# A change to a kernel

A Trainium2 kernel in raw Bass. Each change is traced through the code before it is run; then its result is given, and at the end why.

## The inputs

From the reference program:

~~~python
kernel_name = 'mk_audio_tower_d2_tok_audfeat1024_r4_19f706'
~~~

The reference program's inputs, by name, type and shape:

~~~text
x: float32 [64, 256, 32]
L0_tok_W: float32 [256, 512]
L0_tok_b: float32 [256]
L0_tok_gamma: float32 [256]
L0_tok_beta: float32 [256]
L0_attn_w_qkv: float32 [256, 3072]
L0_attn_w_gates: float32 [256, 16]
L0_attn_w_out: float32 [1024, 256]
L0_ffn_weight: float32 [256, 256]
L0_ffn_aux_weight1: float32 [256, 256]
L0_ffn_aux_weight2: float32 [256, 256]
L0_ffn_bias: float32 [256]
L1_attn_W_qkv: float32 [256, 768]
L1_attn_b_qkv: float32 [768]
L1_attn_W_proj: float32 [256, 256]
L1_attn_b_proj: float32 [256]
L1_ffn_w_gate: float32 [704, 256]
L1_ffn_w_up: float32 [704, 256]
L1_ffn_w_down: float32 [256, 704]
~~~

## The kernel

This version passes the check below. Parts that the changes do not touch are left out, as marked.

~~~python
import numpy as np
import concourse.bass as bass
from concourse import mybir
from contextlib import ExitStack
FP32 = mybir.dt.float32
FP32R = mybir.dt.float32r
BF16 = mybir.dt.bfloat16
U32 = mybir.dt.uint32
ALU = mybir.AluOpType
ACT = mybir.ActivationFunctionType
AX = mybir.AxisListType
P = 128
TOKENS, D = 1024, 256
PAIR = 2 * P
# ... lines 15 to 20 left out
INNER = H0 * DH0
# ... lines 22 to 37 left out
ORDER = {e: order.split() for e, order in {
# ... lines 39 to 55 left out
    "act": """
        turn_tok xT0.0 tables split_qkv3 split_qkv0 split_b xT1.0 split_qkv2 split_qkv1 split_qkv4 split_qkv5
# ... lines 58 to 90 left out
    "pool": """
# ... lines 92 to 94 left out
        ln3_0.1 bias_0.1 tok0.3 tokln0.3 ln3_1.1 bias_1.1 tok1.3 tokln1.3 ln4_0.1 ln4_1.1 ln2_0.2 ones.3
        ln3_0.2 bias_0.2 ln2_1.2 ln2_0.3 ln3_1.2 bias_1.2 ln2_1.3 ln3_0.3 bias_0.3 ln3_1.3 bias_1.3 ln4_0.2
        ln4_1.2 ln4_0.3 ln4_1.3""",
    "sp": """
        load.2 load.3 store_0.0 store_1.0 store_0.1 store_1.1 store_0.2 store_0.3 store_1.2 store_1.3""",
}.items()}
def constants():
# ... lines 102 to 105 left out
    at, other = tok % 32, np.arange(32)[None, :]
    fenwick = np.where((at // SEQ == other // SEQ) & np.isin(at - other, REACH), 0.0, MASKED)
    parity = np.concatenate([tok // DH1 % 2 == e for e in range(2)], 1)
    pick = (tok % 32 == 0) & (tok < 64) & (col >= 0)
    return np.concatenate([ident, causal, fenwick, parity, pick], 1).astype(np.float32)
CONST_COLS = P + 32 + 32 + 2 + P
class Ring:
    def __init__(self, psum, banks, full, free, uses):
        self.psum, self.full_sem, self.free_sem, self.at = psum, full, free, {}
# ... lines 115 to 126 left out
    def filled(self, i, use):
# ... lines 128 to 144 left out
        last = {}
        for use in uses:
            b, k = self.at[use, i]
            last[b] = max(k, last.get(b, 0))
        for b, k in last.items():
            eng.wait_ge(self.full_sem[b], k + 1)
class Steps:
    def __init__(self, eng, sem):
        self.eng, self.sem, self.n = eng, sem, 0
    def done(self, ins):
        ins.then_inc(self.sem, 1)
        self.n += 1
        return ins
    def wait(self):
        self.eng.wait_ge(self.sem, self.n)
def program(nc, x, tok_w, tok_b, tok_gamma, tok_beta, w_qkv, w_gates, w_out, ff_w, ff_a1, ff_a2,
            ff_b, w1_qkv, b1_qkv, w1_proj, b1_proj, w_gate, w_up, w_down, consts, out):
    ctx = ExitStack()
    with ctx:
        def sb(name, shape, dt=FP32):
            return ctx.enter_context(nc.sbuf_tensor(name, shape, dt))
        def sem(name):
            return ctx.enter_context(nc.semaphore(name))
        def floats(buffers):
            return sum(int(np.prod(s[1:])) for _, s, _ in buffers)
        def sharing(*lists):
            made = []
            for buffers in lists:
                with ExitStack() as scope:
                    made += [scope.enter_context(nc.sbuf_tensor(name, shape, dt)) for name, shape, dt in buffers]
            longest = max(lists, key=floats)
            sb("of_" + longest[0][0], [P, floats(longest)])
            return made
        cst = sb("cst", [P, CONST_COLS])
        o = 0
        ident = cst[:, o:o + P]; o += P
# ... lines 181 to 191 stand in the diff
        minus_half = sb("minus_half", [P, 1])
        tokw_h = sb("tokw_hi", [P, PATCH // P, D], FP32R)
        tokw_l = sb("tokw_lo", [P, PATCH // P, D], FP32R)
        def lists(s):
            small = [(f"{k}{s}", shape, dt) for k, shape, dt in (
                ("n_", [P, 2, D], FP32), ("nT_", [P, 2, KC, P], FP32))]
            hidden = [[(f"s1_{s}{j}", [P, H1, 32], FP32), (f"qk1T{s}{j}", [P, 2, 8, 32], FP32),
                       (f"k1s{s}{j}", [P, 8, 2, 32], FP32), (f"mx{s}{j}", [P, H1], FP32),
                       (f"den1{s}{j}", [P, H1], FP32)] for j in range(2)]
            quant = [[(f"hh{s}{j}", [P, FF], FP32), (f"qm{s}{j}", [P, FF], FP32)] for j in range(2)]
            ff = [[(f"ff_u{s}{j}", [P, D], FP32)] for j in range(2)]
            tanh = [[(f"tg{s}{j}", [P, FF], FP32)] for j in range(2)]
            turned = [[(f"hT{s}{j}", [P, FC, P], FP32)] for j in range(2)]
            return small, hidden, quant, ff, tanh, turned
        class Second:
            pass
        def second(s, scope_lists):
            made = {}
            small, hidden, quant, ff, tanh, turned = scope_lists
            for b, shape, dt in small:
                made[b] = sb(b, shape, dt)
            for j in range(2):
                for a, c in ((hidden, quant),):
                    for b, t in zip([q[0] for q in a[j] + c[j]], sharing(a[j], c[j])):
                        made[b] = t
                for b, t in zip([q[0] for q in ff[j] + tanh[j] + turned[j]], sharing(ff[j], tanh[j], turned[j])):
                    made[b] = t
            return made
        with ExitStack() as under:
            wqkv_raw = under.enter_context(nc.sbuf_tensor("wqkv_raw", [P, KC, QKVG], FP32))
        last_lo = []
        outer = ctx
        with ExitStack() as ctx:
            made_b = second("b", lists("b"))
        ctx = outer
        wqkv_l = sb("wqkv_lo", [P, KC, QKVG], FP32R)
# ... lines 228 to 249 left out
        bias_raw, qkT = sharing([("bias_raw", [P, 5 * D], FP32)], [("qkT", [P, 2 * INNER // P, PAIR], FP32)])
# ... lines 251 to 284 left out
            return res[:, i % SLOTS, j, :]
        def kept(i):
            return i - 1 if i and which(i) == which(i - 1) else -1
        psum = ctx.enter_context(nc.psum_tensor("psum", [P, 8, 512], FP32))
        att = psum[:, 2:5, :]
        full = [sem(f"bank{b}_full") for b in range(8)]
        free = [sem(f"bank{b}_free") for b in range(8)]
        first_uses = {**{f"xT{j}": [f"xT{j}"] for j in range(2)}, **{f"tok{j}": [f"tok{j}"] for j in range(2)},
                      "aT": ["aT"], **{f"qk{m}": [f"qk{m}"] for m in range(8)},
                      **{f"v{j}{g}": [f"v{j}{g}"] for j in range(2) for g in range(3)},
                      **{f"s{j}": [f"s{j}0", f"s{j}1"] for j in range(2)},
                      **{f"oT{j}": [f"oT{j}0", f"oT{j}1"] for j in range(2)},
                      **{f"out{j}": [f"out{j}"] for j in range(2)}}
        second_uses = {f"{u}_{j}": [f"{u}_{j}"] for j in range(2)
                       for u in ("nT", "ffn", "bT", "sc1", "mx1", "o1T", "proj", "yT", "down")}
        for j in range(2):
            second_uses[f"qkv1_{j}"] = [f"qk1_{j}", f"val1_{j}"]
            second_uses.update({f"g{g}_{j}": [f"g{g}_{j}", f"u{g}_{j}"] for g in range(2)})
            second_uses[f"hT_{j}"] = [f"hT0_{j}", f"hT1_{j}"]
        prep_uses = {"turn_tok": ["tok_w0", "tok_w1"], "turn_ff": ["ffwT"], "join_ff1": ["c1T"], "join_ff2": ["ffc"],
                     **{f"turn_{w}{k}": [f"wgu{m}{k}{r}" for r in range(2)]
                        for m, w in enumerate(("gate", "up")) for k in range(KC)},
                     "turn_down": ["wdn0", "wdn1", "wdn2"]}
        def split_name(token):
            s, _, i = token.partition(".")
            return s, int(i or 0)
        def uses(table, wanted):
            return [(u, i) for s, i in map(split_name, ORDER["pe"]) if s in table and wanted(s, i) for u in table[s]]
        ring1 = Ring(psum, (0, 1), full, free, uses(first_uses, lambda s, i: True))
        early = Ring(psum, (5, 6, 7), full, free, uses({**prep_uses, **second_uses},
                                                       lambda s, i: s in prep_uses or not which(i)))
        late = Ring(psum, (2, 3, 4), full, free, uses(second_uses, lambda s, i: which(i)))
        prep = early
        def ring2(i):
            return late if which(i) else early
        ld = {k: sem("loaded_" + k) for k in
# ... lines 321 to 327 stand in the diff
        bias_hi = {k: sem("high_" + k) for k in ("tokb", "biases")}
        bias_lo = {k: sem("low_" + k) for k in ("tokb", "biases")}
        prep_hi = {k: sem("high_" + k) for k in ("tok_w", "gate0", "gate1", "up0", "up1")}
        w_scaled = sem("w_scaled")
        w_divided = sem("w_divided")
        w_masked = sem("w_masked")
        w_magic = sem("w_magic")
        w_rounding = sem("w_rounding")
        w_quantised = sem("w_quantised")
        x_hi = sem("x_hi")
        a_hi = sem("a_hi")
        LN = [f"{k}_{j}" for k in range(5) for j in range(2)]
        var_ready = {k: sem("var_ready" + k) for k in LN}
        rstd_ready = {k: sem("rstd_ready" + k) for k in LN}
        n_ready = {k: sem("n_ready" + k) for k in LN}
        h_ready = [sem(f"h_ready{j}") for j in range(2)]
        dve_steps = sem("dve_steps")
        masked = sem("masked")
        exp_done = sem("exp_done")
        mix_done = sem("mix_done")
        o_ready = sem("o_ready")
        b_hi, y_hi, h2_ready, h2_biased, k1_spread, exp1_done, p1_ready, y_ready, tg_ready, hq_ready, stored = (
            [sem(f"{k}{j}") for j in range(2)] for k in
            ("b_hi", "y_hi", "h2_ready", "h2_biased", "k1_spread", "exp1_done", "p1_ready", "y_ready", "tg_ready",
             "hq_ready", "stored"))
        x_v = x.rearrange("(i j p) f -> i p j f", j=2, p=P)
        out_v = out.rearrange("(i j p) f -> i p j f", j=2, p=P)
        def run(e, stages):
            for token in ORDER[e]:
                s, i = split_name(token)
                stages[s](i)
        def cut(k, w):
            a, b = PARTS[k]
            return w[:, :, a:b]
        split_parts = {k: [cut(k, w) for w in (wqkv_h, wqkv_l, wqkv_raw)] for k in PARTS}
        split_parts["w1"] = w1_h[:, :, :], w1_l[:, :, :], w1_raw[:, :, :]
        FP4_PARTS = ([("gate", wgu_raw[:, 0, 2 * g:2 * g + 2, :].rearrange("p c n -> p (c n)")) for g in range(3)]
                     + [("up", wgu_raw[:, 1, 2 * g:2 * g + 2, :].rearrange("p c n -> p (c n)")) for g in range(3)]
                     + [("down", wdn_raw[:, c, :]) for c in range(KC)])
        def fp4_buffers(n_):
            v = FP4_PARTS[n_][1]
            w = v.shape[1]
            s_ = wq_s[n_ % 2]
            return v, wq_n[n_ % 2][:, 0:w], wq_m[:, 0:w], s_[:, 0, 0:w // BLOCK], s_[:, 1, 0:w // BLOCK]
        def in_blocks(v):
            return v.rearrange("p (b e) -> p b e", e=BLOCK)
        def over_blocks(s_):
            return s_.unsqueeze(2).broadcast_to([s_.shape[0], s_.shape[1], BLOCK])
        block = ctx.enter_context(nc.Block())
        @block.sync
        def _(sp):
            def load_w(k, dst, src, **kw):
                sp.dma_start(dst, src, **kw).then_inc(ld[k], 16)
            def part(k):
                a, b = PARTS[k]
                b = min(b, 3 * INNER)
                load_w(k, wqkv_raw[:, :, a:b], w_qkv[:, a:b].rearrange("(c p) n -> p c n", p=P))
                if k == "qkv5":
                    load_w(k, wqkv_raw[:, :, b:QKVG], w_gates.rearrange("(c p) n -> p c n", p=P))
            def load(i):
                if i:
                    ring1.made(sp, i - 1, "xT0", "xT1")
                sp.dma_start(x_in[:, :, :], x_v[i]).then_inc(x_loaded, 16)
            def store(j):
                def stage(i):
                    ring2(i).read_out(sp, i, f"down_{j}")
                    sp.dma_start(out_v[i][:, j, :], res_(i, j)).then_inc(stored[j], 16)
                return stage
# ... lines 396 to 408 stand in the diff
            part("qkv5")
            whole = FF // P
            for m, (k, v) in enumerate((("gate", w_gate), ("up", w_up))):
                load_w(k, wgu_raw[:, m, 0:whole, :], v[0:whole * P, :].rearrange("(c p) n -> p c n", p=P))
                load_w(k, wgu_raw[0:FF - whole * P, m, whole, :], v[whole * P:FF, :])
                if m == 0:
                    for n_, w in enumerate((ff_w, ff_a1, ff_a2)):
                        load_w("ffw", ffw_raw[:, n_], w.rearrange("(c p) n -> p c n", p=P))
            load_w("down", wdn_raw[:, :, :], w_down.rearrange("(c p) n -> p c n", p=P))
            load_w("w1", w1_raw[:, :, :], w1_qkv.rearrange("(c p) n -> p c n", p=P))
            load_w("wproj", wproj_s[:, :, :], w1_proj.rearrange("(c p) n -> p c n", p=P))
            load(1)
            prep.made(sp, 0, "ffwT", "c1T", "ffc")
            load_w("wout", wout_s[:, :, :], w_out.rearrange("(c p) n -> p c n", p=P))
            run("sp", {"load": load, "store_0": store(0), "store_1": store(1)})
            for j in range(2):
                sp.wait_ge(stored[j], 16 * PASSES)
        @block.gpsimd
        def _(pool):
            nc.gpsimd.memset(minus_half[:, :], -0.5).then_inc(filled["minus_half"], 1)
            pool.wait_ge(filled["minus_half"], 1)
            nc.gpsimd.memset(wgu_raw[FF % P:P, :, FC - 1, :], 0.0).then_inc(filled["raw_rows"], 1)
            pool.wait_ge(filled["raw_rows"], 1)
            nc.gpsimd.memset(v_aug[:, :, :, DH0:DH0 + 1], 1.0).then_inc(filled["ones"], 1)
            nc.gpsimd.memset(v1_a[:, :, :, DH1:DH1 + 1], 1.0).then_inc(filled["ones"], 1)
            def power(k, j):
                def stage(i):
                    s = which(i)
                    pool.wait_ge(var_ready[f"{k}_{j}"], i + 1)
                    nc.gpsimd.tensor_tensor(ln_rs[:, s, k, j:j + 1], ln_ve[:, s, k, j:j + 1], minus_half[:, :],
                                            ALU.pow).then_inc(rstd_ready[f"{k}_{j}"], 1)
                return stage
            def bias_h2(j):
                def stage(i):
                    pool.wait_ge(n_ready[f"3_{j}"], i + 1)
                    if i == 0:
                        pool.wait_ge(ld["rows"], 16 * 3)
                    nc.gpsimd.tensor_tensor(res_(i, j), res_(i, j), bp_r, ALU.add).then_inc(h2_biased[j], 1)
                return stage
            def fp4_divide(n_):
                def stage(i):
                    v, xn, m_, scale, inv = fp4_buffers(n_)
                    pool.wait_ge(w_scaled, n_ + 1)
                    nc.gpsimd.tensor_tensor(in_blocks(xn), in_blocks(v), over_blocks(inv),
                                            ALU.mult).then_inc(w_divided, 1)
                return stage
            def fp4_round(n_):
                def stage(i):
                    v, xn, m_, scale, inv = fp4_buffers(n_)
                    pool.wait_ge(w_magic, n_ + 1)
                    nc.gpsimd.tensor_tensor(xn, xn, m_, ALU.add).then_inc(w_rounding, 1)
                    pool.wait_ge(w_rounding, 2 * n_ + 1)
                    nc.gpsimd.tensor_tensor(xn, xn, m_, ALU.subtract).then_inc(w_rounding, 1)
                    pool.wait_ge(w_rounding, 2 * n_ + 2)
                    nc.gpsimd.tensor_tensor(in_blocks(v), in_blocks(xn), over_blocks(scale),
                                            ALU.mult).then_inc(w_quantised, 1)
                return stage
            def ones_b(i):
                ring1.made(pool, i, *[f"qk{m}" for m in range(8)], *[f"v{j}{g}" for j in range(2) for g in range(3)])
                nc.gpsimd.memset(v1_b[:, :, :, DH1:DH1 + 1], 1.0).then_inc(filled["ones_b"], 1)
            run("pool", {**{f"tok{j}": power(0, j) for j in range(2)}, **{f"tokln{j}": power(1, j) for j in range(2)},
                         **{f"ln{k}_{j}": power(k, j) for k in (2, 3, 4) for j in range(2)},
                         "bias_0": bias_h2(0), "bias_1": bias_h2(1), "ones": ones_b,
                         **{f"divide{n_}": fp4_divide(n_) for n_ in range(8)},
                         **{f"round{n_}": fp4_round(n_) for n_ in range(8)}})
        @block.scalar
        def _(act):
            def copy(dst, src):
                return nc.scalar.activation(dst, src, ACT.Copy)
            def split(k):
                def stage(i):
                    hi, _, raw = split_parts[k]
                    act.wait_ge(ld[k], 32 if k == "qkv5" else 16)
                    copy(hi, raw).then_inc(w_hi[k], 1)
# ... lines 483 to 495 stand in the diff
                    b = prep.ready(act, 0, f"tok_w{c}")
                    copy(tokw_h[:, 2 * c:2 * c + 2, :], b.rearrange("p (k n) -> p k n", k=2)).then_inc(
                        prep_hi["tok_w"], 1)
            def out_of_psum(use, dst, after=()):
                def stage(i):
                    prep.made(act, 0, *after)
                    b = prep.ready(act, 0, use)
                    copy(dst, b.rearrange("p (k n) -> p k n", k=KC)).then_inc(prep.emptied(0, use), 1)
                return stage
            def turn_gu(m, w, k):
                def stage(i):
                    for r in range(2):
                        cols = 512 if r == 0 else FF - 512
                        b = prep.ready(act, 0, f"wgu{m}{k}{r}")
                        copy(wgu_h[:, k, m, 512 * r:512 * r + cols], b[:, 0:cols]).then_inc(prep_hi[f"{w}{k}"], 1)
                return stage
            def turn_down(i):
                for g in range(3):
                    b = prep.ready(act, 0, f"wdn{g}").rearrange("p (k n) -> p k n", k=2)
                    if g < 2:
                        copy(wdn[:, 2 * g:2 * g + 2, :], b).then_inc(prep.emptied(0, f"wdn{g}"), 1)
                    else:
                        copy(wdn[:, 4, :], b[:, 0, :])
                        copy(wdn[0:64, 5, :], b[0:64, 1, :]).then_inc(prep.emptied(0, f"wdn{g}"), 1)
            def xT(j):
                def stage(i):
                    ring1.made(act, i if j else i - 1, f"tok{1 - j}")
                    b = ring1.ready(act, i, f"xT{j}")
                    copy(xT_hi[:, :, :], b.rearrange("p (k t) -> p k t", t=P)).then_inc(x_hi, 1)
                return stage
            ON_A = [f"qk{m}" for m in range(8)] + [f"v{j}{g}" for j in range(2) for g in range(3)]
            def aT(i):
                ring1.made(act, i - 1, *ON_A)
                b = ring1.ready(act, i, "aT")
                copy(aT_hi[:, :, :], b.rearrange("p (k t) -> p k t", k=KC)).then_inc(a_hi, 1)
            def qk(m):
                def stage(i):
                    if i == 0:
                        act.wait_ge(bias_lo["tokb"], 1)
                        act.wait_ge(bias_lo["biases"], 1)
                    ring1.made(act, i - 1, "s00", "s01", "s10", "s11")
                    b = ring1.ready(act, i, f"qk{m}")
                    copy(qkT[:, 2 * m:2 * m + 2, :],
                         b.rearrange("p (k t) -> p k t", k=2)).then_inc(ring1.emptied(i, f"qk{m}"), 1)
                return stage
            def v(j, g):
                def stage(i):
                    heads = V_COLS[g][1]
                    act.wait_ge(filled["ones"], 2)
# ... lines 545 to 547 left out
                    last = copy(v_aug[:, j, 6 * g:6 * g + heads, 0:DH0],
# ... lines 549 to 574 left out
            def oT_(j):
                def stage(i):
                    ring1.made(act, i if j else i - 1, f"out{1 - j}")
                    for g in range(2):
                        b = ring1.ready(act, i, f"oT{j}{g}")
                        copy(oT[:, 4 * g:4 * g + 4, :],
                             b.rearrange("p (k t) -> p k t", t=P)).then_inc(ring1.emptied(i, f"oT{j}{g}"), 1)
                return stage
            def copy_out(use, j, after):
                def stage(i):
                    ring2(i).made(act, kept(i), *after)
                    b = ring2(i).ready(act, i, f"{use}_{j}")
                    copy(of("nT_", i)[:, j], b[:, 0:D].rearrange("p (k t) -> p k t", k=KC)).then_inc(
# ... lines 588 to 596 left out
            def high(use, ready, j, after):
                def stage(i):
                    ring2(i).made(act, kept(i), *after)
                    b = ring2(i).ready(act, i, f"{use}_{j}")
                    copy(bT_hi[which(i)][:, :, j * P:(j + 1) * P],
# ... lines 602 to 611 left out
            def val1(j):
                def stage(i):
                    if which(i):
                        act.wait_ge(filled["ones_b"], 1)
                    ring2(i).made(act, kept(i), f"mx1_{j}")
                    b = ring2(i).ready(act, i, f"val1_{j}")
                    copy(v1[which(i)][:, j, :, 0:DH1], b[:, 0:D].rearrange("p (h d) -> p h d", d=DH1)).then_inc(
                        ring2(i).emptied(i, f"val1_{j}"), 1)
                return stage
            def exp1(j):
                def stage(i):
                    ring2(i).read_out(act, i, f"sc1_{j}")
                    s1 = of("s1_", i, j)
                    nc.scalar.activation(s1[:, :, :], s1[:, :, :], ACT.Exp, scale=DH1 ** -0.5).then_inc(exp1_done[j], 1)
                return stage
            def gate(j, g):
                def stage(i):
                    b = ring2(i).ready(act, i, f"g{g}_{j}")
                    nc.scalar.activation(of("tg", i, j)[:, g * HALF:(g + 1) * HALF], b[:, 0:HALF], ACT.Tanh,
                                         scale=0.5).then_inc(tg_ready[j], 1)
                return stage
            def down(j):
                def stage(i):
                    hT = of("hT", i, j)
                    b = ring2(i).ready(act, i, f"hT0_{j}").rearrange("p (k t) -> p k t", t=P)
                    copy(hT[:, 0:4, :], b).then_inc(ring2(i).emptied(i, f"hT0_{j}"), 1)
                    b = ring2(i).ready(act, i, f"hT1_{j}").rearrange("p (k t) -> p k t", t=P)
                    copy(hT[:, 4, :], b[:, 0, :])
                    copy(hT[0:FF % P, 5, :], b[0:FF % P, 1, :]).then_inc(ring2(i).emptied(i, f"hT1_{j}"), 1)
                return stage
            run("act", {
                **{f"xT{j}": xT(j) for j in range(2)}, "aT": aT, **{f"qk{m}": qk(m) for m in range(8)},
                **{f"v{j}{g}": v(j, g) for j in range(2) for g in range(3)},
                "s0": tanh(0), "s1": tanh(1), "e0": exp(0), "e1": exp(1), "oT0": oT_(0), "oT1": oT_(1),
                **{"split_" + k: split(k) for k in DIRECT}, "turn_tok": turn_tok, "tables": tables, "split_b": split_b,
                "turn_ff": out_of_psum("ffwT", ffwT[:, :, :]),
                "join_ff1": out_of_psum("c1T", c1T[:, :, :], ("tok_w0", "tok_w1")),
                "join_ff2": out_of_psum("ffc", ffc[:, :, :]),
                **{f"turn_{w}{k}": turn_gu(m, w, k) for m, w in enumerate(("gate", "up")) for k in range(KC)},
                "turn_down": turn_down,
                **{s + f"_{j}": f for j in range(2) for s, f in (
                    ("nT", copy_out("nT", j, (f"proj_{j}",))), ("ffn", ffn(j)),
                    ("bT", high("bT", b_hi, j, (f"g1_{j}", f"u1_{j}"))), ("spread", spread(j)), ("val1", val1(j)),
                    ("exp1", exp1(j)), ("o1T", copy_out("o1T", j, ())), ("yT", high("yT", y_hi, j, ())),
# ... lines 656 to 661 stand in the diff
                wide = [v.shape[0], blocks, BLOCK]
                scale, inv = s_[:, 0, 0:blocks], s_[:, 1, 0:blocks]
                st.done(nc.vector.tensor_reduce(scale, vb, AX.X, ALU.max, apply_absolute_value=True))
                st.wait()
                st.done(nc.vector.tensor_scalar(scale, scale, 1.0 / 6.0, 1e-12, ALU.mult, ALU.max))
                st.wait()
                st.done(nc.vector.reciprocal(inv, scale))
                st.wait()
                st.done(nc.vector.scalar_tensor_tensor(out=vb, in0=vb, scalar=BELOW_ONE,
                                                       in1=inv.unsqueeze(2).broadcast_to(wide),
                                                       op0=ALU.mult, op1=ALU.mult))
                st.wait()
                st.done(nc.vector.tensor_scalar(m_.bitcast(U32), v.bitcast(U32), 0x7F800000, None, ALU.bitwise_and))
                st.wait()
                st.done(nc.vector.tensor_scalar(m_, m_, 1.0, 1.5 * 2.0 ** 22, ALU.max, ALU.mult))
                st.wait()
                st.done(nc.vector.tensor_tensor(v, v, m_, ALU.add))
                st.wait()
                st.done(nc.vector.tensor_tensor(v, v, m_, ALU.subtract))
                st.wait()
                nc.vector.tensor_tensor(vb, vb, scale.unsqueeze(2).broadcast_to(wide), ALU.mult).then_inc(then, 1)
            def low(dst, src, hi):
                return nc.vector.tensor_tensor(dst, src, hi.bitcast(FP32), ALU.subtract)
            def split(k):
                def stage(i):
                    hi, lo, raw = split_parts[k]
                    dve.wait_ge(w_hi[k], 1)
                    low(lo, raw, hi).then_inc(w_lo[k], 1)
                return stage
            def split_bias(k, cols):
                def stage(i):
                    dve.wait_ge(bias_hi[k], 1)
                    low(bias_parts[32:64, cols], bias_raw[32:64, cols],
                        bias_parts[32:64, cols]).then_inc(bias_lo[k], 1)
                return stage
            def turn_tok(i):
# ... lines 698 to 701 left out
            def fp4_scale(n_):
                def stage(i):
                    k = FP4_PARTS[n_][0]
                    v, xn, m_, scale, inv = fp4_buffers(n_)
                    dve.wait_ge(ld[k], 16 if k == "down" else 32)
                    dve.wait_ge(filled["raw_rows"], 1)
# ... lines 708 to 761 left out
            def tokB(j):
                def stage(i):
                    dve.wait_ge(var_ready[f"0_{j}"], i + 1)
                    if i == 0:
                        dve.wait_ge(ld["rows"], 16 * 3)
# ... lines 767 to 791 left out
            def qk(m):
                def stage(i):
                    if i == 0:
                        dve.wait_ge(bias_hi["tokb"], 1)
                        dve.wait_ge(bias_hi["biases"], 1)
                        dve.wait_ge(bias_lo["tokb"], 1)
                        dve.wait_ge(bias_lo["biases"], 1)
# ... lines 799 to 803 left out
            def mask(j):
                def stage(i):
                    ring1.read_out(dve, i, f"s{j}0", f"s{j}1")
                    t = tanh_s[:, :, :, :].rearrange("p e c q -> p (e c) q")
                    if i == 0:
                        dve.wait_ge(ld["consts"], 16)
# ... lines 810 to 812 left out
            def mix(j):
                def stage(i):
# ... lines 815 to 825 left out
                    for g in range(3):
# ... lines 827 to 829 left out
                        last = nc.vector.tensor_tensor(
# ... lines 831 to 958 left out
            run("dve", {
# ... lines 960 to 964 left out
                "split_tokb": split_bias("tokb", slice(0, D)), "split_b": split_bias("biases", slice(D, 5 * D)),
# ... lines 966 to 974 left out
        def _(pe):
            def mm(o_, a, b, first, last):
                return nc.tensor.matmul(o_, a, b, start=first, stop=last)
            def mm3(o_, a_hi, a_lo, b_hi, b_lo, chunks, begun=False):
                for c in range(chunks):
                    mm(o_, a_hi(c), b_hi(c), c == 0 and not begun, False)
                    mm(o_, a_hi(c), b_lo(c), False, False)
                    last = mm(o_, a_lo(c), b_hi(c), False, c == chunks - 1)
                return last
            def turn_tok(i):
                pe.wait_ge(ld["consts"], 16)
                pe.wait_ge(ld["tokw"], 16)
                for g in range(2):
# ... lines 988 to 992 left out
                    last.then_inc(prep.filled(0, f"tok_w{g}"), 1)
            def turn_ff(i):
                pe.wait_ge(ld["ffw"], 16 * 3)
# ... lines 996 to 1000 left out
                last.then_inc(prep.filled(0, "ffwT"), 1)
            def join_ff1(i):
                prep.read_out(pe, 0, "ffwT")
                b = prep.claim(pe, 0, "c1T")
                for n_ in range(KC):
                    for k in range(KC):
                        last = mm(b[:, n_ * D:(n_ + 1) * D], ffw_raw[:, 1, k, n_ * P:(n_ + 1) * P], ffwT[:, k, :],
                                  k == 0, k == KC - 1)
                last.then_inc(prep.filled(0, "c1T"), 1)
            def join_ff2(i):
                prep.read_out(pe, 0, "c1T")
                b = prep.claim(pe, 0, "ffc")
                for m in range(KC):
                    for k in range(KC):
                        last = mm(b[:, m * D:(m + 1) * D], c1T[:, k, m * P:(m + 1) * P], ffw_raw[:, 2, k, :],
                                  k == 0, k == KC - 1)
                last.then_inc(prep.filled(0, "ffc"), 1)
            def turn_gu(m, k):
                def stage(i):
                    pe.wait_ge(w_quantised, 3 * (m + 1))
                    for r in range(2):
                        b = prep.claim(pe, 0, f"wgu{m}{k}{r}")
                        for c in (range(4) if r == 0 else range(4, FC)):
                            w = min(P, FF - c * P)
                            last = nc.tensor.transpose(b[:, (c - 4 * r) * P:(c - 4 * r) * P + w],
                                                       wgu_raw[0:w, m, c, k * P:(k + 1) * P], ident[0:w, 0:w])
                        last.then_inc(prep.filled(0, f"wgu{m}{k}{r}"), 1)
                return stage
            def turn_down(i):
                pe.wait_ge(w_quantised, 8)
                for g in range(3):
                    b = prep.claim(pe, 0, f"wdn{g}")
                    for k in range(2):
                        w = min(P, FF - (2 * g + k) * P)
                        for c in range(KC):
                            last = nc.tensor.transpose(b[0:w, k * D + c * P:k * D + (c + 1) * P],
                                                       wdn_raw[:, c, (2 * g + k) * P:(2 * g + k) * P + w], ident)
                    last.then_inc(prep.filled(0, f"wdn{g}"), 1)
            def tiles(j):
                return slice(j * P, (j + 1) * P)
            def xT(j):
                def stage(i):
                    pe.wait_ge(ld["consts"], 16)
                    pe.wait_ge(x_loaded, 16 * (i + 1))
                    b = ring1.claim(pe, i, f"xT{j}")
                    for k in range(PATCH // P):
                        last = nc.tensor.transpose(b[:, k * P:(k + 1) * P], x_in[:, j, k * P:(k + 1) * P], ident)
                    last.then_inc(ring1.filled(i, f"xT{j}"), 1)
                return stage
            def tok(j):
                def stage(i):
# ... lines 1052 to 1060 stand in the diff
            def aT(i):
                for j in range(2):
                    pe.wait_ge(n_ready[f"1_{j}"], i + 1)
                b = ring1.claim(pe, i, "aT")
                for j in range(2):
                    for k in range(KC):
                        last = nc.tensor.transpose(b[:, k * PAIR + j * P:k * PAIR + (j + 1) * P],
                                                   n0[:, j, k * P:(k + 1) * P], ident)
                last.then_inc(ring1.filled(i, "aT"), 1)
            def split_before(i, *parts):
                if i == 0:
                    for k in parts:
                        pe.wait_ge(w_lo[k], 1)
            def qk(m):
                def stage(i):
                    ring1.read_out(pe, i, "aT")
                    split_before(i, f"qkv{m // 2}")
                    b = ring1.claim(pe, i, f"qk{m}")
                    for k in range(2):
                        w = slice((2 * m + k) * P, (2 * m + k + 1) * P)
                        last = mm3(b[:, k * PAIR:(k + 1) * PAIR], lambda c: wqkv_h[:, c, w], lambda c: wqkv_l[:, c, w],
                                   lambda c: aT_hi[:, c, :], lambda c: aT_lo[:, c, :], KC)
                    last.then_inc(ring1.filled(i, f"qk{m}"), 1)
                return stage
            def values(j, g):
                def stage(i):
                    ring1.read_out(pe, i, "aT")
                    split_before(i, "qkv4" if g < 2 else "qkv5")
                    first, heads = V_COLS[g]
                    cols = heads * DH0 + (H0 if g == 2 else 0)
                    b = ring1.claim(pe, i, f"v{j}{g}")[:, 0:cols]
                    w = slice(first, first + cols)
                    mm3(b, lambda c: aT_hi[:, c, tiles(j)], lambda c: aT_lo[:, c, tiles(j)],
                        lambda c: wqkv_h[:, c, w], lambda c: wqkv_l[:, c, w],
                        KC).then_inc(ring1.filled(i, f"v{j}{g}"), 1)
                return stage
            def scores(j):
                def stage(i):
                    ring1.read_out(pe, i, *[f"qk{m}" for m in range(8)])
                    banks = [ring1.claim(pe, i, f"s{j}{e}") for e in range(2)]
                    for hd in range(H0):
                        e, c = hd % 2, hd // 2
                        rows_ = slice(DH0 * e, DH0 * (e + 1))
                        for g in range(4):
                            t = slice(j * P + 32 * g, j * P + 32 * g + 32)
                            last = mm(banks[e][32 * g:32 * g + 32, 32 * c:32 * c + 32],
                                      qkT[rows_, H0 // 2 + c, t], qkT[rows_, c, t], True, True)
                        if c == H0 // 2 - 1:
                            last.then_inc(ring1.filled(i, f"s{j}{e}"), 1)
                return stage
            def mix(j):
                def stage(i):
# ... lines 1113 to 1116 left out
                    for hd in range(H0):
                        at = hd % 6 * (DH0 + 1)
                        for g in range(4):
                            q = slice(32 * g, 32 * g + 32)
                            last = mm(att[q, hd // 6, at:at + DH0 + 1], probs[q, j, hd % 2, hd // 2, :],
                                      v_aug[q, j, hd, :], True, True)
                    last.then_inc(mix_done, 1)
                return stage
            def oT_(j):
                def stage(i):
                    pe.wait_ge(o_ready, 2 * i + j + 1)
                    for g in range(2):
                        b = ring1.claim(pe, i, f"oT{j}{g}")
                        for k in range(4):
                            c = 4 * g + k
                            last = nc.tensor.transpose(b[:, k * P:(k + 1) * P], o_sb[:, c * P:(c + 1) * P], ident)
                        last.then_inc(ring1.filled(i, f"oT{j}{g}"), 1)
                return stage
            def out_(j):
                def stage(i):
                    if i == 0:
                        pe.wait_ge(ld["wout"], 16)
                    b = ring1.claim(pe, i, f"out{j}")
                    ring1.read_out(pe, i, f"oT{j}0", f"oT{j}1")
                    for c in range(INNER // P):
                        last = mm(b[:, 0:D], oT[:, c, :], wout_s[:, c, :], c == 0, c == INNER // P - 1)
                    last.then_inc(ring1.filled(i, f"out{j}"), 1)
                return stage
            def turned(use, ready, j, first=False):
                def stage(i):
                    pe.wait_ge(ready, i + 1)
                    if first and which(i):
                        pe.wait_ge(o_ready, 2 * PASSES)
                    b = ring2(i).claim(pe, i, f"{use}_{j}")
                    for k in range(KC):
                        last = nc.tensor.transpose(b[:, k * P:(k + 1) * P], of("n_", i)[:, j, k * P:(k + 1) * P], ident)
                    last.then_inc(ring2(i).filled(i, f"{use}_{j}"), 1)
                return stage
            def ffn(j):
                def stage(i):
                    if i == 0:
                        prep.read_out(pe, 0, "ffc")
# ... lines 1159 to 1165 stand in the diff
                return stage
            def proj(j):
                def stage(i):
                    if i == 0:
                        pe.wait_ge(ld["wproj"], 16)
                    ring2(i).read_out(pe, i, f"o1T_{j}")
                    b = ring2(i).claim(pe, i, f"proj_{j}")
                    for c in range(KC):
                        last = mm(b[:, 0:D], of("nT_", i)[:, j, c, :], wproj_s[:, c, :], c == 0, c == KC - 1)
                    last.then_inc(ring2(i).filled(i, f"proj_{j}"), 1)
                return stage
            def qkv1(j):
                def stage(i):
                    s = which(i)
                    ring2(i).read_out(pe, i, f"bT_{j}")
                    if i == 0:
                        pe.wait_ge(w_lo["w1"], 1)
# ... lines 1183 to 1189 stand in the diff
                return stage
            def scores1(j):
                def stage(i):
                    qk1T, k1s = of("qk1T", i, j), of("k1s", i, j)
                    if i == 0:
                        pe.wait_ge(filled["tables"], 1)
                    b = ring2(i).claim(pe, i, f"sc1_{j}")
                    pe.wait_ge(k1_spread[j], i + 1)
                    mm(b.rearrange("p (h k) -> p h k", h=H1), ident_16[:, :],
                       fenwick_16[:, :].unsqueeze(1).broadcast_to([P, H1, 32]), True, False)
                    for blk in range(8):
                        for g in range(4):
                            q = slice(32 * g, 32 * g + 32)
                            last = mm(b[q, 64 * blk:64 * (blk + 1)], qk1T[q, 0, blk, :],
                                      k1s[q, blk, :, :].rearrange("p e t -> p (e t)"), False, blk == 7)
                    last.then_inc(ring2(i).filled(i, f"sc1_{j}"), 1)
                return stage
            def mix1(j):
                def stage(i):
                    if i == 0:
                        pe.wait_ge(filled["ones"], 2)
                    pe.wait_ge(p1_ready[j], i + 1)
                    ring2(i).read_out(pe, i, f"val1_{j}")
                    b = ring2(i).claim(pe, i, f"mx1_{j}")
                    for hd in range(H1):
                        for g in range(4):
                            q = slice(32 * g, 32 * g + 32)
                            last = mm(b[q, hd * (DH1 + 1):(hd + 1) * (DH1 + 1)], p1T(i, j)[q, hd, :],
                                      v1[which(i)][q, j, hd, :], True, True)
                    last.then_inc(ring2(i).filled(i, f"mx1_{j}"), 1)
                return stage
            def o1T(j):
                def stage(i):
                    ring2(i).read_out(pe, i, f"mx1_{j}")
                    b = ring2(i).claim(pe, i, f"o1T_{j}")
                    for k in range(KC):
                        last = nc.tensor.transpose(b[:, k * P:(k + 1) * P], of("n_", i)[:, j, k * P:(k + 1) * P], ident)
                    last.then_inc(ring2(i).filled(i, f"o1T_{j}"), 1)
                return stage
            def gate_up(j, g):
                def stage(i):
# ... lines 1231 to 1234 left out
                    for m, u in enumerate("gu"):
                        b = ring2(i).claim(pe, i, f"{u}{g}_{j}")
                        cols = slice(g * HALF, (g + 1) * HALF)
                        mm3(b[:, 0:HALF], lambda c: bT_hi[s][:, c, tiles(j)], lambda c: bT_lo[s][:, c, tiles(j)],
                            lambda c: wgu_h[:, c, m, cols], lambda c: wgu_l[:, c, m, cols],
                            KC).then_inc(ring2(i).filled(i, f"{u}{g}_{j}"), 1)
                return stage
            def hT_(j):
                def stage(i):
                    pe.wait_ge(hq_ready[j], i + 1)
                    for m in range(2):
# ... lines 1246 to 1250 left out
                        last.then_inc(ring2(i).filled(i, f"hT{m}_{j}"), 1)
                return stage
            def down(j):
                def stage(i):
# ... lines 1255 to 1258 left out
                    for c in range(FC):
                        w = min(P, FF - c * P)
                        last = mm(b[:, 0:D], of("hT", i, j)[0:w, c, :], wdn[0:w, c, :], c == 0, c == FC - 1)
                    last.then_inc(ring2(i).filled(i, f"down_{j}"), 1)
# ... lines 1263 to 1296 left out
~~~

## The check

Each version is built for the chip and then run in the instruction-level simulator with its race detector on. The run must end, and the outputs must be finite and agree with the reference within bounds. A version can fail by a data race, a semaphore race, a deadlock, NaN or inf, wrong values, a read of memory that it has not written, or a refusal by the build. The simulator fills memory that was never written with NaN and refuses most reads of bytes that still belong to an earlier tile.

## Change 1, to the kernel above

~~~diff
--- before.py
+++ after.py
@@ -181,11 +181,11 @@
         causal = cst[:, o:o + 32]; o += 32
         fenwick = cst[:, o:o + 32]; o += 32
         parity = cst[:, o:o + 2]; o += 2
-        pick = cst[0:64, o:o + P]
+        pick = cst[:, o:o + P]
         rows = sb("rows", [P, 3, D])
         gamma_r, beta_r, bp_r = (rows[:, n, :] for n in range(3))
         bias_parts = sb("bias_parts", [P, 5 * D], FP32R)
-        tokb_p, ffb_p, b1_p = bias_parts[0:64, 0:D], bias_parts[0:64, D:2 * D], bias_parts[0:64, 2 * D:5 * D]
+        tokb_p, ffb_p, b1_p = bias_parts[:, 0:D], bias_parts[:, D:2 * D], bias_parts[:, 2 * D:5 * D]
         pick_r = sb("pick_r", [P, P], FP32R)
         ident_16 = sb("ident_16", [P, P], BF16)
         fenwick_16 = sb("fenwick_16", [P, 32], BF16)
@@ -321,7 +321,7 @@
               ("consts", "tokw", "rows", "biases", "tokb", "qkv0", "qkv1", "qkv2", "qkv3", "qkv4", "qkv5",
                "wout", "ffw", "w1", "wproj", "gate", "up", "down")}
         x_loaded = sem("x_loaded")
-        filled = {k: sem("filled_" + k) for k in ("minus_half", "raw_rows", "ones", "ones_b", "tables")}
+        filled = {k: sem("filled_" + k) for k in ("minus_half", "raw_rows", "ones", "ones_b", "tables", "bias_rows")}
         DIRECT = [f"qkv{p}" for p in range(6)] + ["w1"]
         w_hi = {k: sem("high_" + k) for k in DIRECT}
         w_lo = {k: sem("low_" + k) for k in DIRECT}
@@ -396,13 +396,16 @@
             load_w("consts", cst[:, :], consts)
             load_w("tokw", tokw_raw[:, :, :], tok_w.rearrange("(c p) f -> p c f", p=P))
             load(0)
-            load_w("tokb", bias_raw[0:64, 0:D], tok_b.partition_broadcast(64))
+            sp.wait_ge(filled["bias_rows"], 2)
+            for row in (0, 32):
+                load_w("tokb", bias_raw[row:row + 1, 0:D], tok_b.partition_broadcast(1))
             for n_, v in enumerate((tok_gamma, tok_beta, b1_proj)):
                 load_w("rows", rows[:, n_, :], v.partition_broadcast(P))
             part("qkv3")
             part("qkv0")
-            load_w("biases", bias_raw[0:64, D:2 * D], ff_b.partition_broadcast(64))
-            load_w("biases", bias_raw[0:64, 2 * D:5 * D], b1_qkv.partition_broadcast(64))
+            for row in (0, 32):
+                load_w("biases", bias_raw[row:row + 1, D:2 * D], ff_b.partition_broadcast(1))
+                load_w("biases", bias_raw[row:row + 1, 2 * D:5 * D], b1_qkv.partition_broadcast(1))
             part("qkv2")
             part("qkv1")
             part("qkv4")
@@ -483,13 +486,13 @@
                 return stage
             def tables(i):
                 act.wait_ge(ld["consts"], 16)
-                copy(pick_r[0:64, :], pick)
-                act.wait_ge(ld["tokb"], 16)
-                copy(tokb_p, bias_raw[0:64, 0:D]).then_inc(bias_hi["tokb"], 1)
+                copy(pick_r[:, :], pick)
+                act.wait_ge(ld["tokb"], 32)
+                copy(bias_parts[0:64, 0:D], bias_raw[0:64, 0:D]).then_inc(bias_hi["tokb"], 1)
             def split_b(i):
                 copy(ident_16[:, :], ident)
                 copy(fenwick_16[:, :], fenwick).then_inc(filled["tables"], 1)
-                act.wait_ge(ld["biases"], 32)
+                act.wait_ge(ld["biases"], 64)
                 copy(bias_parts[0:64, D:5 * D], bias_raw[0:64, D:5 * D]).then_inc(bias_hi["biases"], 1)
             def turn_tok(i):
                 for c in range(2):
@@ -656,6 +659,8 @@
                     ("g0", gate(j, 0)), ("g1", gate(j, 1)), ("hT", down(j)))}})
         @block.vector
         def _(dve):
+            nc.vector.memset(bias_raw[0:64, :], 0.0).then_inc(filled["bias_rows"], 1)
+            nc.vector.memset(bias_parts[64:128, :].bitcast(FP32), 0.0).then_inc(filled["bias_rows"], 1)
             st = Steps(dve, dve_steps)
             def quantise(v, blocks, m_, s_, then):
                 vb = in_blocks(v)
@@ -1052,9 +1057,10 @@
                     if i == 0:
                         prep.read_out(pe, 0, "tok_w0", "tok_w1")
                         pe.wait_ge(bias_lo["tokb"], 1)
+                        pe.wait_ge(filled["bias_rows"], 2)
                     b = ring1.claim(pe, i, f"tok{j}")[:, 0:D]
                     ring1.read_out(pe, i, f"xT{j}")
-                    mm(b, pick_r[0:64, :], tokb_p, True, False)
+                    mm(b, pick_r[:, :], tokb_p, True, False)
                     mm3(b, lambda c: xT_hi[:, c, :], lambda c: xT_lo[:, c, :], lambda c: tokw_h[:, c, :],
                         lambda c: tokw_l[:, c, :], PATCH // P, begun=True).then_inc(ring1.filled(i, f"tok{j}"), 1)
                 return stage
@@ -1159,7 +1165,7 @@
                         pe.wait_ge(bias_lo["biases"], 1)
                     ring2(i).read_out(pe, i, f"nT_{j}")
                     b = ring2(i).claim(pe, i, f"ffn_{j}")[:, 0:D]
-                    mm(b, pick_r[0:64, :], ffb_p, True, False)
+                    mm(b, pick_r[:, :], ffb_p, True, False)
                     for c in range(KC):
                         last = mm(b, of("nT_", i)[:, j, c, :], ffc[:, c, :], False, c == KC - 1)
                     last.then_inc(ring2(i).filled(i, f"ffn_{j}"), 1)
@@ -1183,7 +1189,7 @@
                         pe.wait_ge(bias_lo["biases"], 1)
                     for use, w in ((f"qk1_{j}", slice(0, 2 * D)), (f"val1_{j}", slice(2 * D, 3 * D))):
                         o_ = ring2(i).claim(pe, i, use)[:, 0:w.stop - w.start]
-                        mm(o_, pick_r[0:64, :], b1_p[:, w], True, False)
+                        mm(o_, pick_r[:, :], b1_p[:, w], True, False)
                         mm3(o_, lambda c: bT_hi[s][:, c, tiles(j)], lambda c: bT_lo[s][:, c, tiles(j)],
                             lambda c: w1_h[:, c, w], lambda c: w1_l[:, c, w], KC,
                             begun=True).then_inc(ring2(i).filled(i, use), 1)
~~~

### Trace

1. Hunks in order.
 - `pick` becomes `cst[:, o:o + P]`; `tokb_p`, `ffb_p`, `b1_p` become 128-row views of `bias_parts`.
 - `filled` gains the semaphore `bias_rows`.
 - SP waits `bias_rows` >= 2. It loads `tok_b` to rows 0 and 32 of `bias_raw[:, 0:D]`, and `ff_b` and `b1_qkv` to rows 0 and 32 of columns D:2D and 2D:5D.
 - ACT copies all of `pick_r`, and waits `tokb` at 32 and `biases` at 64.
 - DVE gains two memsets: `bias_raw[0:64, :]`, and `bias_parts[64:128, :]` seen as FP32.
 - PE `tok` gains a wait on `bias_rows`; the bias matmuls in `tok`, `ffn` and `qkv1` contract over 128 rows.

2. Constant columns. `pick` starts at 128 + 32 + 32 + 2 = 194 and ends at 322, and `CONST_COLS = P + 32 + 32 + 2 + P` is 322, so the slice fits. `load_w("consts", cst[:, :], consts)` fills all 128 rows. The host array is `(tok % 32 == 0) & (tok < 64) & (col >= 0)`: ones in rows 0 and 32, zeros elsewhere, and zeros in rows 64 and 96 because of `tok < 64`. The added half of the contraction therefore has zero weights.

3. Is every byte that the wider matmul reads written? `bias_parts[64:128, :]` is written over all 1280 columns by the second memset. Rows 0:64, columns 0:D come from `copy(bias_parts[0:64, 0:D], bias_raw[0:64, 0:D])`, and columns D:5D from the `split_b` copy. `pick_r[:, :]` is written in full. A zero weight times NaN would be NaN, so this coverage matters; it has no gap.

4. Are the rows of `bias_raw` that ACT reads all written? The first memset covers 0:64 over 5*D columns. The DMAs then overwrite rows 0 and 32: `tokb` D columns, `biases` D and 3D columns. Rows 1-31 and 33-63 stay zero. Everything ACT copies is initialised.

5. Order of memset against DMA. The DVE memsets stand first in the Vector block, with no wait in front, and each increments `bias_rows` by 1. SP's `sp.wait_ge(filled["bias_rows"], 2)` needs both, in whatever order they land, so the value 2 has a single meaning. The `biases` DMAs are issued later from the same SP sequencer, behind that wait, so they are ordered after the memset too. The wait-before-issue is what the Trainium skill asks for in its DMA page: the semaphore wait happens on the issuing sequencer.

6. Semaphore counts. `tokb`: the loop over (0, 32) issues one DMA per row, 2 x 16 = 32, and ACT waits 32. `biases`: two DMAs per row, 4 x 16 = 64, and ACT waits 64. The Trainium skill warns that with several DMAs in flight on one semaphore an intermediate value says nothing; here both waits are for the full total. The printed waits on these two names are ACT's alone; DVE goes through `bias_hi`. No printed wait keeps the old 16 or 32.

7. Could the new SP wait deadlock? Before it SP has issued `consts`, `tokw` and `load(0)`, whose `if i` branch is skipped at i = 0. The DVE memsets depend on nothing. SP passes once they finish. PE's new wait sits beside `bias_lo["tokb"]`, itself downstream of SP's wait. There is no cycle.

8. Does ACT see the memset rows, which no DMA rewrites? The chain is memset, `bias_rows`, SP, DMA, `ld["tokb"]` 32, ACT copy. It is transitive and complete, and for `biases` likewise.

9. DVE's `low(bias_parts[32:64, cols], bias_raw[32:64, cols], bias_parts[32:64, cols])` reads rows 33-63 that DVE itself set by memset. Same-engine read after write is not safe merely by the pipeline flush. Here `dve.wait_ge(bias_hi[k], 1)` comes first, and ACT's increment is downstream of the memset completion. Both SBUF inputs start at partition 32, the same quadrant.

10. Values. Row 0 of `bias_parts` is the rounded bias. Row 32 is first the rounded bias, then raw minus rounded. Rows 33-63 give 0 - 0 = 0. The pick matmul sums rows 0 and 32: high plus low, the bias. Rows 64-127 add 0 x 0. This equals the previous result, where the non-picked rows had weight zero.

11. The alias: `bias_raw` shares its space with `qkT`. Could a memset land on live `qkT` bytes? The memset precedes everything on DVE, and ACT's first write of `qkT` waits `bias_lo["tokb"]` and `bias_lo["biases"]`, both downstream of it. Printed lines put only these two buffers in that space, and `of_bias_raw` is then reserved for it.

12. PE reads of `bias_parts[64:128]`. `tok` at i = 0 waits `filled["bias_rows"]` at 2 before `mm(b, pick_r[:, :], tokb_p, True, False)`. `ffn` and `qkv1` have no such wait of their own; they have a first-pass `tok` ahead of them on PE. They work on data derived from `tok`'s output, and `ffn` at i = 0 waits `bias_lo["biases"]`. That chain runs through SP's `bias_rows` >= 2, so it covers the second memset as well. Two independent lines close it.

13. `pick_r` has no increment of its own. Its copy is followed on ACT by the `tokb` copy, which increments `bias_hi["tokb"]`. ScalarE's queue is strict FIFO and PE's `bias_lo["tokb"]` follows from that increment. Only the row count of the first copy grew.

14. Operand legality. The matmul has a K = 128 stationary operand of 128 columns, and moving widths of 256, 512 and 256, each at most 512 fp32 in one bank. Both operands start at partition 0. The start flag and output region are unchanged, so the bank clearing is as before. The memsets start at partitions 0 and 64, 64 rows each. `partition_broadcast(1)` gives a one-row source matching `bias_raw[row:row + 1, ...]`; one-row DMAs are slow, not illegal.

15. The FP32R question. `bias_parts[64:128, :].bitcast(FP32)` is written as FP32 and later read as FP32R by PE. Might the builder demand a rounded producer? The printed kernel does give each FP32R operand an FP32R-typed writer, even the 0/1 `pick_r`, which is a reason for unease. The value 0.0 is the same in either format, so the numbers cannot suffer. The Trainium skill does not say whether such a memset is refused. This stays the open risk.

16. Space: no tensor grows. Semaphores: one more, on a count of roughly 130, under the 256 on the core, of which some are reserved.

17. Weighing. No race, stale count, cycle or unwritten byte was found. The riskiest new access is PE's read of `bias_parts[64:128]`, closed by `pe.wait_ge(filled["bias_rows"], 2)` for order and by the second memset for content. The remaining doubt is a build refusal over the FP32 view of that memset. The forecast is a pass.

Verdict before the run: it passes the check (chance of passing: 84 in 100).

### Result

The version passed the check.

## Why change 1 passed

A near version failed with a data race:

~~~text
RaceCondition: Serialization hazard (Pool instruction with Q7 core 0 writing SBUF partitions 64-79 then Pool instruction with Q7 core 4 writing SBUF partitions 64-79): the earlier instruction is Pool instruction #6 and engine Pool is only synchronized with Pool instructions through #4 when the current instruction issues; two Q7 cores both reading, or both writing, the same 16 SBUF partitions at the same time can corrupt data and hang the Pool engine (seen on trn2 hardware). Make the Pool engine wait for the earlier instruction's completion before it issues the current one.
Earlier instruction:
[cut]
~~~

From that version to this one:

~~~diff
--- before.py
+++ after.py
@@ -429,6 +429,4 @@
         @block.gpsimd
         def _(pool):
-            nc.gpsimd.memset(bias_raw[0:64, :], 0.0).then_inc(filled["bias_rows"], 1)
-            nc.gpsimd.memset(bias_parts[64:128, :].bitcast(FP32), 0.0).then_inc(filled["bias_rows"], 1)
             nc.gpsimd.memset(minus_half[:, :], -0.5).then_inc(filled["minus_half"], 1)
             pool.wait_ge(filled["minus_half"], 1)
@@ -662,4 +660,6 @@
         @block.vector
         def _(dve):
+            nc.vector.memset(bias_raw[0:64, :], 0.0).then_inc(filled["bias_rows"], 1)
+            nc.vector.memset(bias_parts[64:128, :].bitcast(FP32), 0.0).then_inc(filled["bias_rows"], 1)
             st = Steps(dve, dve_steps)
             def quantise(v, blocks, m_, s_, then):
~~~

The easiest place to break it was the choice of engine for the two new zero fills. Here they are `nc.vector.memset(bias_raw[0:64, :], 0.0)` and `nc.vector.memset(bias_parts[64:128, :].bitcast(FP32), 0.0)`. The Vector engine has no Q7 cores, and the two fills touch different tensors. SP's wait for 2 on `bias_rows` orders both before the bias DMAs, and PE's wait orders its reads.

The near version put these fills first on Pool, with no wait behind them. Cores are counted from the operand's start partition, so core 0 at 64-79 means a start at 64, and core 4 at 64-79 a start at 0. The likely pair is the `bias_parts[64:128, :]` fill (#6) and the following `memset(minus_half[:, :], -0.5)`. The printed part of the message does not name the tensors. Pool was synchronized only through #4.

The deciding rule is the message's: two Q7 cores writing the same 16 partitions need a completion wait between their instructions. Different tensors do not excuse it. Moving the fills leaves Pool with `minus_half`, its wait, the `wgu_raw` fill, its wait, and then the `ones` fills, which both start at partition 0.

The run on a chip is not run.

The trace in hindsight. The forecast was right. Steps 5, 7 and 12 decided it by tracing `bias_rows` from the Vector memsets to SP and PE. Steps 3 and 4 closed the unwritten bytes. No step asked what engine placement prevents, so the Pool core hazard was left unexamined.

Step 11 is false in "`of_bias_raw` is then reserved for it". `sharing` names the reservation after the longest list: `bias_raw` has 5 * 256 = 1280 floats, and `qkT`, written in eight pairs, has 16 * 256 = 4096, so it is `of_qkT`. The ordering argument there still stands.

The result settles step 15's doubt: the build accepts the FP32 view of the FP32R tensor. Step 15's claim about every FP32R writer rested partly on left-out lines.

To carry over. When full-height or offset memsets are added or moved on Pool, work out each Q7 core's partitions from the operand's start partition, and check for a completion wait before the next Pool instruction with a different start, even if the tensors differ.
